# A change to a kernel

A Trainium2 kernel in Tile for eight cores. Each change is traced through the code before it is run; then its result is given, and at the end why.

## The inputs

From the reference program:

~~~python
kernel_name = 'mk_cond_resid_d1_seqx_r4_d7d879'
_drawn_inputs = setup_float32
def setup_float32(seed: int=0):
    np.random.seed(seed)
    _w = jnp.asarray
    def _rec_inputs():
        import jax
        import jax.numpy as jnp
        _rk = jax.random.key(0)
        x = -0.0005207 + 1.001 * jax.random.normal(jax.random.fold_in(_rk, 1), (16, 256, 256), jnp.float32)
        _lenS = 256 - jax.random.randint(jax.random.fold_in(_rk, 7), (16,), 0, max(1, 256 // 4) + 1, jnp.int32)
        _lenS2 = 256 - jax.random.randint(jax.random.fold_in(_rk, 8), (16,), 0, max(1, 256 // 4) + 1, jnp.int32)
        fside_Bx8_0 = jax.random.uniform(jax.random.fold_in(_rk, 11), (16, 8), jnp.float32, 0.0, 0.556406)
        condB_sharedgateprob = jax.random.uniform(jax.random.fold_in(_rk, 12), (16,), jnp.float32, 0.0, 0.794948)
        return (x, fside_Bx8_0, condB_sharedgateprob)
    x, fside_Bx8_0, condB_sharedgateprob = _rec_inputs()
    def _L0_cond_setup():
        import jax, jax.numpy as jnp
        import numpy as np
        E, B, S, D, F = (8, 2, 256, 256, 1024)
        key = jax.random.key(0)
        ks = jax.random.split(key, 9)
        sc_d = 1.0 / np.sqrt(D)
        sc_f = 1.0 / np.sqrt(F)
        hidden_states = jax.random.normal(ks[0], (B, S, D), dtype=jnp.float32)
        gating_probs = jax.nn.softmax(jax.random.normal(ks[1], (B, E), dtype=jnp.float32), axis=-1)
        shared_gate_prob = jax.nn.sigmoid(jax.random.normal(ks[2], (B, 1), dtype=jnp.float32))
        Wg = jax.random.normal(ks[3], (E, D, F), dtype=jnp.float32) * sc_d
        Wu = jax.random.normal(ks[4], (E, D, F), dtype=jnp.float32) * sc_d
        Wd = jax.random.normal(ks[5], (E, F, D), dtype=jnp.float32) * sc_f
        Sg = jax.random.normal(ks[6], (D, F), dtype=jnp.float32) * sc_d
        Su = jax.random.normal(ks[7], (D, F), dtype=jnp.float32) * sc_d
        Sd = jax.random.normal(ks[8], (F, D), dtype=jnp.float32) * sc_f
        return {'hidden_states': hidden_states, 'gating_probs': gating_probs, 'shared_gate_prob': shared_gate_prob, 'Wg': Wg, 'Wu': Wu, 'Wd': Wd, 'Sg': Sg, 'Su': Su, 'Sd': Sd}
    _L0_cond_all = _L0_cond_setup()
    _L0_cond_in = {k: v for k, v in _L0_cond_all.items() if k in ('Wg', 'Wu', 'Wd', 'Sg', 'Su', 'Sd')}
    del _L0_cond_all
    return {'x': x, 'fside_Bx8_0': fside_Bx8_0, 'condB_sharedgateprob': condB_sharedgateprob, 'L0_cond_Wg': _L0_cond_in['Wg'], 'L0_cond_Wu': _L0_cond_in['Wu'], 'L0_cond_Wd': _L0_cond_in['Wd'], 'L0_cond_Sg': _L0_cond_in['Sg'], 'L0_cond_Su': _L0_cond_in['Su'], 'L0_cond_Sd': _L0_cond_in['Sd']}
def setup_float32(seed=0):
    import zlib
    import numpy as np
    out = dict(_drawn_inputs(seed))
    spreads = {}
    factors = {}
    for name, (base, spread) in spreads.items():
        noise = np.random.default_rng([zlib.crc32(name.encode()), seed]).standard_normal(out[name].shape)
        drawn = base * np.exp(spread * noise) if base else spread * noise
        out[name] = jnp.asarray(drawn.astype(out[name].dtype))
    for name, factor in factors.items():
        out[name] = (out[name] * factor).astype(out[name].dtype)
    return out
def setup_inputs():
    return {k: jnp.asarray(v).astype(jnp.bfloat16) for k, v in setup_float32(0).items()}
~~~

## The kernel

This version passes the check below.

~~~python
from contextlib import ExitStack
from concourse import mybir, masks
from concourse.libnrt import PhysicalAddress, logical_to_physical_core_id
from concourse.kernels.custom_comms.operand import get_peer_info
BF = mybir.dt.bfloat16
F32 = mybir.dt.float32
ACT = mybir.ActivationFunctionType
ALU = mybir.AluOpType
ENG = mybir.EngineType
E, F, D = 9, 1024, 256
GROUPS = [list(range(8))]
QUARTERS = [slice(d, d + 64) for d in (0, 128, 64, 192)]
LAG = (5, 6)
TOKENS = (256, 192, 64)
H_SUMS = [[(9, 0, 2, 1), (10, 4, 5, 1)], [(11, 5, 7, 1), (12, 6, 8, 1)], [(13, 2, 6, 1), (14, 7, 8, 1)], [(15, 0, 1, -1),
          (16, 3, 4, -1)], [(17, 1, 10, 1)], [(18, 3, 9, 1)], [(19, 10, 9, 1)], [(20, 16, 12, -1)], [(21, 12, 5,
          -1)], [(22, 14, 2, -1)], [(23, 14, 15, 1)]]
W_SUMS = [[(6, 2, 3, -1), (7, 4, 5, -1)], [(8, 0, 4, 1), (9, 2, 5, 1)], [(10, 2, 4, 1), (11, 3, 5, 1)], [(12, 1, 6, 1)],
          [(13, 0, 7, 1)], [(14, 0, 12, -1)], [(15, 13, 1, -1)], [(16, 1, 3, -1)]]
PRODUCTS = [(17, 1), (11, 5), (18, 6), (19, 12), (20, 2), (21, 9), (13, 7), (5, 11), (12, 10), (22, 13), (23, 0), (9, 14),
            (2, 15), (10, 16), (14, 8)]
C_SUMS = [[15, 1, 9, 1], [16, 5, 15, 1], [17, 3, 13, -1], [18, 6, 16, 1], [19, 4, 14, -1], [20, 11, 17, 1], [21, 18, 20,
          1], [22, 19, 21, 1], [23, 12, 2, -1], [24, 16, 17, 1], [25, 19, 23, 1], [26, 24, 25, 1], [27, 8, 10,
          1], [28, 21, 27, -1], [29, 0, 1, 1], [30, 7, 13, 1], [31, 29, 30, -1], [32, 8, 14, 1], [33, 32, 18,
          -1], [34, 7, 12, -1], [35, 14, 15, -1], [36, 34, 35, 1]]
C_OUT = [(22, 1), (26, 1), (28, 1), (31, 1), (33, 1), (36, 1)]
POOL_GROUPS = (0, 1, 2, 3, 4, 5, 7, 9, 11)
LAG3 = 7
TAIL = 24
LEAD = 1
def input_shard_spec():
    s = ("core_a", "core_b", "hbm")
    return {"x": (s, None, None), "fside_Bx8_0": (s, None), "condB_sharedgateprob": (s,)}
def gather_to_rank0(tc, cc, pieces, waits):
    for arm in tc.SwitchCoreId([ENG.Pool, ENG.SP]):
        node = arm.pa.node_id
        base = arm.logical - arm.logical % 8
        r = arm.logical - base
        pa0 = PhysicalAddress.from_phys(logical_to_physical_core_id(base, node), node_id=node)
        if r:
            peer = get_peer_info(arm.pa, pa0)
            for sem, _, parts, _ in pieces:
                for src, dst in parts:
                    cc.remote_dma(dst(r), src, remote_sem=sem, local_sem=sem, pid=pa0.pnc,
                                  routing_id=pa0.rid, dma_engine_mask=peer.peer_dma_mask)
            for sem, _, parts, _ in pieces:
                cc.wait_inc(sem, bin(peer.peer_dma_mask).count("1") * len(parts),
                            acquire_for_writing=[src for src, _ in parts], block_collective=True)
        else:
            total = 0
            for k in range(1, 8):
                pk = PhysicalAddress.from_phys(logical_to_physical_core_id(base + k, node), node_id=node)
                total += bin(get_peer_info(pk, pa0).peer_dma_mask).count("1")
            for k, piece in enumerate(pieces):
                piece[3](True)
                if k == 0:
                    cc.wait_entry_barrier(synchronizes=[p[1] for p in pieces])
                for sem, sent in waits:
                    if sent[-1] is piece:
                        cc.wait_inc(sem, total * sum(len(p[2]) for p in sent), acquire=[p[1] for p in sent])
                        for p in sent:
                            p[3](False)
def kernel(tc, ins, outs):
    nc = tc.nc
    out = outs[0].rearrange("b s d -> (b s) d").rearrange("(r n) d -> n r d", r=8)
    xrows = ins["x"].rearrange("b s d -> (b s) d")
    x = ins["x"].rearrange("b s d -> (b s) d").rearrange("(q p) d -> p q d", p=128)
    Wg, Wu, Wd = ins["L0_cond_Wg"], ins["L0_cond_Wu"], ins["L0_cond_Wd"]
    Sg, Su, Sd = ins["L0_cond_Sg"], ins["L0_cond_Su"], ins["L0_cond_Sd"]
    with ExitStack() as ctx:
        const = ctx.enter_context(tc.sbuf_pool(name="const", bufs=1))
        work = ctx.enter_context(tc.sbuf_pool(name="work", bufs=3))
        pairs = ctx.enter_context(tc.sbuf_pool(name="pairs", bufs=3))
        keep = ctx.enter_context(tc.sbuf_pool(name="keep", bufs=1))
        pg = ctx.enter_context(tc.psum_pool(name="pg", bufs=3))
        pu = ctx.enter_context(tc.psum_pool(name="pu", bufs=3))
        pacc = ctx.enter_context(tc.psum_pool(name="pacc", bufs=2))
        xs = const.tile([128, 2, D], BF, name="xs")
        wg = [const.tile([128, 2, F], BF, name=f"wg{e}") for e in range(E)]
        wu = [const.tile([128, 2, F], BF, name=f"wu{e}") for e in range(E)]
        wdall = const.tile([128, 8 * E, D], BF, name="wdall")
        wd = [wdall[:, e * 8:(e + 1) * 8] for e in range(E)]
        gsrc = [(Wg[e] if e < 8 else Sg).rearrange("(c p) f -> p c f", p=128) for e in range(E)]
        usrc = [(Wu[e] if e < 8 else Su).rearrange("(c p) f -> p c f", p=128) for e in range(E)]
        dsrc = [(Wd[e] if e < 8 else Sd).rearrange("(c p) f -> p c f", p=128) for e in range(E)]
        gp = const.tile([128, 2, 8], BF, name="gp")
        sg = const.tile([128, 2], BF, name="sg")
        ident = const.tile([128, 128], BF, name="ident")
        warm = const.tile([128, 128], BF, name="warm")
        xq0 = const.tile([128, D], BF, name="xq0")
        xq1 = const.tile([128, 128], BF, name="xq1")
        every = [const.tile([128, 7, 2, D], BF, name=f"every{p}") for p in range(2)]
        every_q = [const.tile([32, 7, D], BF, name=f"every_q{i}") for i in range(2)]
        arrivals = (*every_q[::-1], *every[::-1])
        def load_gu(e, lo, hi):
            f = slice(lo * 128, hi * 128)
            nc.sync.dma_start(out=wg[e][:, :, f], in_=gsrc[e][:, :, f])
            nc.sync.dma_start(out=wu[e][:, :, f], in_=usrc[e][:, :, f])
        def load_d(e, lo, hi):
            nc.sync.dma_start(out=wd[e][:, lo:hi], in_=dsrc[e][:, lo:hi])
        xT = const.tile([128, 2, 2, 128], BF, name="xT")
        xT2 = const.tile([128, 2, 256], BF, name="xT2")
        with tc.manual_schedule(engines={ENG.SP, ENG.Pool, ENG.Activation}):
            nc.gpsimd.dma_start(out=gp[:].rearrange("p b e -> p (b e)"),
                                in_=ins["fside_Bx8_0"].rearrange("b e -> (b e)").partition_broadcast(128))
            nc.gpsimd.dma_start(out=sg[:], in_=ins["condB_sharedgateprob"][:].partition_broadcast(128))
            masks.make_identity(nc, ident[:])
            nc.sync.dma_start(out=xs[:, 0], in_=x[:, 0])
            load_gu(0, 0, 2)
            nc.sync.dma_start_transpose(out=xT[:, 1], in_=xrows[128:256])
            nc.vector.memset(warm[:], 0.0)
            nc.vector.memset(xq0[96:128], 0.0)
            nc.scalar.activation(out=wg[0][:, 0, 256:257], in_=warm[:, 0:1], func=ACT.Silu)
            nc.scalar.dma_start(out=wg[0][:, :, 256:512], in_=gsrc[0][:, :, 256:512])
            nc.scalar.dma_start(out=wu[0][:, :, 256:512], in_=usrc[0][:, :, 256:512])
            load_gu(0, 4, 6)
            load_gu(0, 6, 8)
            load_gu(1, 0, 2)
            load_d(0, 0, 4)
            load_gu(1, 2, 4)
            load_gu(1, 4, 6)
            load_d(0, 4, 8)
            load_gu(1, 6, 8)
            for e in range(2, 4):
                for c in range(0, 8, 4):
                    load_gu(e, c, c + 4)
                    load_d(e - 1, c, c + 4)
            for e in range(4, E + 1):
                for c in range(0, 8, 4 if e == 8 else 8):
                    if e < E:
                        load_gu(e, c, c + (4 if e == 8 else 8))
                for c in range(0, 8, 4):
                    load_d(e - 1, c, c + 4)
                if e == 6:
                    for q in range(2):
                        nc.sync.dma_start_transpose(out=xT2[:, :, q * 128:q * 128 + 128],
                                                    in_=xrows[256 + q * 128:384 + q * 128])
                    for q in range(1, 2):
                        nc.sync.dma_start(out=xs[:, q], in_=x[:, q])
                    nc.sync.dma_start(out=xq0[64:96], in_=xrows[448:480])
                    for dh in range(2):
                        nc.sync.dma_start(out=xq1[64 + dh * 32:96 + dh * 32],
                                          in_=xrows[480:512, dh * 128:(dh + 1) * 128])
        coef = const.tile([128, 2, E], F32, name="coef")
        om = const.tile([128, 2], F32, name="om")
        hsum, wsum, hpair, hsum3, wsum3 = {}, {}, {}, {}, {}
        NH, NW, PRE = len([op for ins in H_SUMS for op in ins]), len([op for ins in W_SUMS for op in ins]), 3
        sm = const.tile([128, 960], F32, name="sm")
        sm7 = sm[:, 0:896].rearrange("p (i t) -> p i t", t=128)
        sm15 = sm[:].rearrange("p (i t) -> p i t", t=64)
        r = [const.tile([128, 128], F32, name=f"r{i}") for i in range(4)]
        def sum_weights(w, v, eng):
            eng.tensor_add(out=w[:, :, 0:2], in0=v[:, :, :, 0:128], in1=v[:, :, :, 128:256])
            eng.tensor_sub(out=w[:, :, 2:4].rearrange("p i a d -> p i (a d)"), in0=v[:, :, 0], in1=v[:, :, 1])
            eng.tensor_add(out=w[:, :, 4], in0=v[:, :, 0, 0:128], in1=v[:, :, 1, 128:256])
        def sum_weights_half(n):
            if n % 2 == 0:
                wsum[-1] = pairs.tile([128, NW * 256], BF, name="wsum", bufs=2)
            w = wsum[-1][:, n % 2 * 1280:n % 2 * 1280 + 1280].rearrange("p (i k d) -> p i k d", i=2, k=5)
            e, c = divmod(n % 18 * 4, 8)
            sum_weights(w, wd[e][:, c:c + 4].rearrange("p (i j) d -> p i j d", j=2),
                        nc.vector)
            wsum[n] = w
        def sum_hidden_half(n):
            t = pairs.tile([128, 15 * 128], BF, name="hsum", bufs=3)[:, 0:1280].rearrange("p (i k d) -> p i k d", i=2, k=5)
            h, m = hpair[n], TOKENS[n // 18] // 2
            nc.vector.tensor_add(out=t[:, :, 0:2, 0:m], in0=h[:, :, 0].rearrange("p i (a d) -> p i a d", a=2),
                                 in1=h[:, :, 1].rearrange("p i (a d) -> p i a d", a=2))
            nc.vector.tensor_sub(out=t[:, :, 2:4, 0:m], in0=h[:, :, :, m:2 * m], in1=h[:, :, :, 0:m])
            nc.vector.tensor_add(out=t[:, :, 4, 0:m], in0=h[:, :, 0, 0:m], in1=h[:, :, 1, m:2 * m])
            hsum[n] = t
        def emit_sum(eng, ins, block, slot, base):
            def term(i):
                idx = [op[i] for op in ins]
                if len(idx) == 1:
                    return block(slice(idx[0], idx[0] + 1)) if idx[0] < base else slot(slice(idx[0] - base, idx[0] - base + 1))
                return block(slice(idx[0], idx[1] + 1, idx[1] - idx[0]))
            lo = ins[0][0] - base
            f = eng.tensor_add if ins[0][3] > 0 else eng.tensor_sub
            f(out=slot(slice(lo, lo + len(ins))), in0=term(1), in1=term(2))
        def weight_steps(g):
            if g == 3:
                w = keep.tile([128, 8 * E * TOKENS[2]], BF, name="h2")[:, 0:NW * 256]
            elif g in POOL_GROUPS:
                w = pairs.tile([128, NW * 256], BF, name="wpre", bufs=PRE)[:]
            else:
                w = pairs.tile([128, NW * 256], BF, name="wsum", bufs=2)[:]
            w = w.rearrange("p (i t d) -> p i t d", t=2, d=128)
            v = wdall[:, g * 6:g * 6 + 6].rearrange("p (t k) (j d) -> p (k j) t d", t=2, j=2)
            wsum3[g] = (v, w)
            for ins in W_SUMS:
                yield lambda ins=ins: emit_sum(nc.gpsimd if g in POOL_GROUPS else nc.vector, ins,
                                               lambda sl: v[:, sl], lambda sl: w[:, sl], 6)
        def hidden_sums(g):
            h = hpair[1, g][:].rearrange("p (t k) (i d) -> p (k i) t d", t=2, i=3)
            t = pairs.tile([128, NH * 128], BF, name="hsum", bufs=3)[:].rearrange("p (i t d) -> p i t d", t=2, d=64)
            hsum3[g] = (h, t)
            for ins in H_SUMS:
                emit_sum(nc.vector, ins, lambda sl: h[:, sl], lambda sl: t[:, sl], 9)
        def down_group(g, part):
            if g == part == 0:
                m_acc[1] = [pacc.tile([128, 8, 64], F32, name=f"m1{i}", tag="acc") for i in range(2)]
            todo = [(tr, m) for tr in range(2) for m in range(15)]
            (h, t), (v, w) = hsum3[g], wsum3[g]
            for tr, m in todo[part * 10:part * 10 + 10]:
                a, b = PRODUCTS[m]
                a = h[:, a, tr] if a < 9 else t[:, a - 9, tr]
                b = v[:, b, tr] if b < 6 else w[:, b - 6, tr]
                nc.tensor.matmul(m_acc[1][m // 8][:, m % 8], b, a, start=g + tr == 0 and m % 8 == 0,
                                 stop=g == 11 and tr == 1, skip_group_check=True)
        def take_group():
            for i in range(2):
                n = 8 - i
                nc.scalar.copy(out=sm15[:, 8 * i:8 * i + n], in_=m_acc[1][i][:, 0:n])
        def combine_group():
            csum = pairs.tile([128, NW * 128], F32, name="csum", tag="wsum", bufs=2)[:].rearrange("p (i t) -> p i t", t=64)
            def ref(i):
                return sm15[:, i] if i < 15 else csum[:, i - 15]
            for d, x0, x1, sign in C_SUMS:
                yield lambda: (nc.gpsimd.tensor_add if sign > 0 else nc.gpsimd.tensor_sub)(
                    out=ref(d), in0=ref(x0), in1=ref(x1))
            for k, (i, sign) in enumerate(C_OUT):
                t, d = divmod(k, 2)
                o = slice(t * 64, (t + 1) * 64)
                yield lambda: (nc.gpsimd.tensor_add if sign > 0 else nc.gpsimd.tensor_sub)(
                    out=yT[:, d, o], in0=xT2[:, d, o], in1=ref(i))
        def down_products(p, k):
            n, i = divmod(p * 36 + k, 2)
            e, c = divmod(k * 2, 8)
            m = TOKENS[p] // 2
            h, t, w = hpair[n][:, i], hsum[n][:, i, :, 0:m], wsum[n][:, i]
            ha, hb = h[:, 0, 0:m], h[:, 1, m:2 * m]
            ba, bb = wd[e][:, c, 0:128], wd[e][:, c + 1, 128:256]
            if k == 0:
                m_acc[p] = [pacc.tile([128, 4, 128], F32, name=f"m{p}{i}", tag="acc") for i in range(2)]
            for m1, (a, b) in enumerate(((t[:, 4], w[:, 4]), (hb, w[:, 2]), (t[:, 0], bb), (t[:, 3], w[:, 1]),
                                         (t[:, 1], ba), (ha, w[:, 3]), (t[:, 2], w[:, 0]))):
                dst = m_acc[p][m1 // 4][:, m1 % 4]
                if p:
                    dst, a, b = dst[:, 0:m], b, a
                nc.tensor.matmul(dst, a, b, start=k == 0 and m1 % 4 == 0, stop=k == 35, skip_group_check=True)
        m_acc = {}
        def take_products(p):
            m = 128 if p == 0 else TOKENS[p] // 2
            for i in range(2):
                n = 4 - i
                nc.scalar.copy(out=sm7[:, 4 * i:4 * i + n, 0:m], in_=m_acc[p][i][:, 0:n, 0:m])
        def combine_products(p, xb, yb):
            m = 128 if p == 0 else TOKENS[p] // 2
            m1, n4, m5, n7, m2, m3, m6 = [sm7[:, i, 0:m] for i in range(7)]
            c11, c12, c21, c22 = [t[:, 0:m] for t in r]
            v = w = nc.gpsimd
            yield lambda: v.tensor_sub(out=c11, in0=m1, in1=n4)
            yield lambda: w.tensor_add(out=c12, in0=m3, in1=m5)
            yield lambda: w.tensor_sub(out=c21, in0=m2, in1=n4)
            yield lambda: w.tensor_sub(out=c22, in0=m1, in1=m2)
            yield lambda: v.tensor_sub(out=c11, in0=c11, in1=m5)
            yield lambda: w.tensor_add(out=c22, in0=c22, in1=m3)
            yield lambda: w.tensor_add(out=yb(1, 0), in0=c21, in1=xb(1, 0))
            yield lambda: w.tensor_add(out=yb(0, 1), in0=c12, in1=xb(0, 1))
            yield lambda: v.tensor_sub(out=c11, in0=c11, in1=n7)
            yield lambda: w.tensor_add(out=c22, in0=c22, in1=m6)
            yield lambda: v.tensor_add(out=yb(0, 0), in0=c11, in1=xb(0, 0))
            yield lambda: w.tensor_add(out=yb(1, 1), in0=c22, in1=xb(1, 1))
        items = [(p, e, c0) for p in range(2) for e in range(E) for c0 in range(0, 8, 2)]
        items += [(2, e, c0) for e in range(E) for c0 in range(0, 8, 4)]
        b = [(2, e, c0) for e in range(E) for c0 in range(0, 8, 2)]
        state = {}
        def project(dst, w, it, q=None):
            p, e, c0 = it
            xt = (lambda k: xT[:, :, k], lambda k: xT2[:, k, 0:192], lambda k: xT2[:, k, 192:256])[p]
            if it == (0, 0, 0):
                for k in range(2):
                    for j in range(2):
                        nc.tensor.matmul(dst[:, j, q * 128:(q + 1) * 128], w[:, k, j * 128:(j + 1) * 128],
                                         xT[:, q, k], start=j + k + q == 0, stop=k == 1, skip_group_check=True)
                return
            for j in range(dst.shape[1]):
                for k in range(2):
                    nc.tensor.matmul(dst[:, j, :], w[:, k, (c0 + j) * 128:(c0 + j + 1) * 128],
                                     xt(k), start=k == 0, stop=k == 1)
        def gate_up(it):
            p, e, c0 = it
            n = TOKENS[p]
            g = pg.tile([128, 2, 256], F32, name="g")[:].rearrange("p j t -> p (j t)")
            u = pu.tile([128, 2, 256], F32, name="u")[:].rearrange("p j t -> p (j t)")
            s = work.tile([128, 2, 256], BF, name="s")[:].rearrange("p j t -> p (j t)")
            v = work.tile([128, 2, 256], BF, name="v")[:].rearrange("p j t -> p (j t)")
            g, u, s, v = [t[:, 0:(4 if p == 2 else 2) * n].rearrange("p (j t) -> p j t", t=n) for t in (g, u, s, v)]
            if it == (0, 0, 0):
                for q in range(2):
                    project(g, wg[e], it, q)
                    project(u, wu[e], it, q)
            else:
                project(g, wg[e], it)
            nc.scalar.activation(out=s, in_=g, func=ACT.Silu)
            if it != (0, 0, 0):
                project(u, wu[e], it)
            if p == 2:
                if "h2" not in state:
                    state["h2"] = keep.tile([128, 8 * E * TOKENS[2]], BF, name="h2")[:].rearrange("p (c t) -> p c t", t=TOKENS[2])
                h2 = state["h2"]
                h = h2[:, e * 8 + c0:e * 8 + c0 + 4]
                nc.vector.scalar_tensor_tensor(out=h, in0=u, scalar=coef[:, 1, e:e + 1], in1=s,
                                               op0=ALU.mult, op1=ALU.mult)
                for c in range(0, 4, 2):
                    state[p, e, c0 + c] = h[:, c:c + 2]
            else:
                k, i = divmod(c0 // 2 + e * 4, 2 + p)
                if i == 0 and p == 0:
                    hpair[k] = pairs.tile([128, 1152], BF, name="hpair", bufs=4)[:, 0:1024].rearrange(
                        "p (i j t) -> p i j t", i=2, j=2)
                elif i == 0:
                    hpair[1, k] = pairs.tile([128, 1152], BF, name="hpair", bufs=4)[:].rearrange("p (c t) -> p c t", t=192)
                h = hpair[1, k][:, 2 * i:2 * i + 2] if p else hpair[k][:, i]
                nc.scalar.activation(out=v, in_=u, func=ACT.Copy, scale=coef[:, p, e:e + 1])
                nc.vector.tensor_mul(out=h, in0=s, in1=v)
                if p and i == 2:
                    hidden_sums(k)
                elif p == 0 and i:
                    sum_hidden_half(k)
                    sum_weights_half(k)
                state[it] = h
        def down_by_fours(pair, acc, t):
            for i, it in enumerate(pair):
                p, e, c0 = it
                h = state[it]
                for j in range(2):
                    o = i * 64 + j * 32
                    nc.tensor.matmul(acc[o:o + 32, :], h[:, j, t:t + 32], wd[e][:, c0 + j, :],
                                     start=e == 0 and c0 < 4, stop=e == E - 1 and c0 >= 4, skip_group_check=True)
        def down_last_quarter(lo, hi, late, t):
            chunks = [(it, j) for it in b for j in range(2)]
            first, rest = chunks[:-TAIL], chunks[-TAIL:]
            n = len(first) // 2 - LEAD
            work = []
            for g in range(4):
                rows = slice(g * 32, (g + 1) * 32)
                dh = slice(g % 2 * 128, (g % 2 + 1) * 128)
                side = first[:n] if g < 2 else first[n:]
                work.append([((lo, hi)[g // 2][rows, :], c, dh, i == 0, i == len(side) - 1) for i, c in enumerate(side)]
                            + [(late[g // 2][rows, :], c, QUARTERS[g], i == 0, i == TAIL - 1)
                               for i, c in enumerate(rest)])
            busy = [0] * 4
            while any(work):
                g = min((g for g in range(4) if work[g]), key=lambda g: (busy[g], g))
                dst, ((p, e, c0), j), d, start, stop = work[g].pop(0)
                nc.tensor.matmul(dst, state[p, e, c0][:, j, t:t + 32], wd[e][:, c0 + j, d], start=start, stop=stop,
                                 skip_group_check=True)
                busy[g] += d.stop - d.start
        y = const.tile([128, 2, D], BF, name="y")
        yT = const.tile([128, 2, TOKENS[1]], BF, name="yT")
        y1 = const.tile([128, 2, D], BF, name="y1")
        def finish(cc, p, ys):
            ev = every[p]
            blocks = [(q, slice(0, min(128, TOKENS[p] - q * 128))) for q in range(2)]
            def store(own):
                for q, o in blocks:
                    rows = out[p * 256 + q * 128:p * 256 + q * 128 + o.stop]
                    if own:
                        nc.sync.dma_start(out=rows[:, 0], in_=ys[o, q])
                    else:
                        nc.sync.dma_start(out=rows[:, 1:8], in_=ev[o, :, q])
            if p == 0:
                parts = [(ys.rearrange("p q d -> p (q d)"), lambda r: ev[:, r - 1].rearrange("p q d -> p (q d)"))]
            else:
                parts = [(ys[o, q], lambda r, q=q, o=o: ev[o, r - 1, q]) for q, o in blocks]
            return cc.sems[p], ev[:].rearrange("p r q d -> p r (q d)"), parts, store
        def finish_third_quarter(cc, acc):
            part = work.tile([128, D], F32, name="part_q0", tag="s")[0:64]
            sums = [work.tile([128, D], F32, name=f"sum_q0{i}", tag="s")[0:32] for i in range(2)]
            yq = const.tile([32, D], BF, name="yq0")
            ev, rows = every_q[0], out[448:480]
            nc.vector.tensor_add(out=part, in0=acc[64:128], in1=xq0[64:128])
            for i in range(2):
                o = slice(i * 32, (i + 1) * 32)
                nc.vector.tensor_add(out=sums[i], in0=acc[o], in1=part[o])
            nc.vector.tensor_add(out=yq[:], in0=sums[0], in1=sums[1])
            def store(own):
                if own:
                    nc.gpsimd.dma_start(out=rows[:, 0], in_=yq[:])
                else:
                    nc.sync.dma_start(out=rows[:, 1:8], in_=ev[:])
            return cc.sems[2], ev[:], [(yq[:], lambda r: ev[:, r - 1])], store
        def fold_last_quarter(lo, hi):
            part = work.tile([128, 256], F32, name="part_q1", tag="v")[0:64, 0:128]
            early = work.tile([128, 256], F32, name="early_q1", tag="v")[:, 0:64]
            for c in range(0, 128, 64):
                nc.vector.tensor_add(out=part[:, c:c + 64], in0=hi[64:128, c:c + 64], in1=xq1[64:128, c:c + 64])
            for i in range(2):
                d = slice(i * 64, (i + 1) * 64)
                nc.vector.tensor_add(out=early[d], in0=lo[0:64, d], in1=part[:, d])
            return early
        def finish_last_quarter(cc, late, early):
            yq = const.tile([128, 64], BF, name="yq1")
            ev, rows = every_q[1], out[480:512]
            for i in range(2):
                rs = slice(i * 64, (i + 1) * 64)
                nc.vector.tensor_add(out=yq[rs], in0=late[i][rs], in1=early[rs])
            parts = [(yq[k * 32:(k + 1) * 32], d) for k, d in enumerate(QUARTERS)]
            own = work.tile([128, 512], BF, name="own_q1", tag="v")[0:32, 0:D]
            for src, d in parts:
                nc.vector.tensor_copy(out=own[:, d], in_=src)
            def store(mine):
                if mine:
                    nc.gpsimd.dma_start(out=rows[:, 0], in_=own)
                else:
                    nc.sync.dma_start(out=rows[:, 1:8], in_=ev[:])
            return cc.sems[3], ev[:], [(src, lambda r, d=d: ev[:, r - 1, d]) for src, d in parts], store
        with tc.manual_schedule(engines={ENG.PE, ENG.DVE, ENG.Activation}):
            dummy = pu.tile([128, 512], F32, name="dummy", tag="u")
            def warmup(n):
                for _ in range(n):
                    nc.tensor.matmul(dummy[:, 0:128], warm[:], warm[:], start=True, stop=True)
            warmup(17)
            for c in range(2):
                pt = pg.tile([128, 128], BF, name=f"pt{c}", tag="g")
                nc.tensor.transpose(pt[:], xs[:, 0, c * 128:(c + 1) * 128], ident[:])
                nc.vector.tensor_copy(out=xT[:, 0, c], in_=pt[:])
            warmup(3)
            nc.vector.tensor_scalar(out=om[:], in0=sg[:], scalar1=-1.0, scalar2=1.0, op0=ALU.mult, op1=ALU.add)
            for blk in range(2):
                nc.vector.tensor_scalar(out=coef[:, blk, 0:8], in0=gp[:, blk, :], scalar1=om[:, blk:blk + 1],
                                        scalar2=None, op0=ALU.mult)
            nc.vector.tensor_copy(out=coef[:, :, 8], in_=sg[:])
            combine = [combine_products(0, lambda t, d: xs[:, t, d * 128:(d + 1) * 128],
                                        lambda t, d: y[:, t, d * 128:(d + 1) * 128]),
                       combine_group()]
            for i, it in enumerate(items):
                gate_up(it)
                if it == (0, 7, 0):
                    for t in arrivals:
                        head = t[0:1].rearrange("p r q d -> p (r q d)") if len(t.shape) == 4 else \
                            t[0:1].rearrange("p r d -> p (r d)")
                        nc.gpsimd.tensor_copy(out=head[:, 0:1], in_=state[0, 7, 0][0:1, 0, 0:1])
                    cc = ctx.enter_context(tc.collective(replica_groups=GROUPS, sems=4,
                                                         shared_outs=[t[:] for t in arrivals]))
                k = i - LAG[0]
                if 0 <= k < 36:
                    down_products(0, k)
                if k == 35:
                    take_products(0)
                if k > 35:
                    for _ in range(2):
                        for step in combine[0]:
                            step()
                            break
                g, part = divmod(i - 36 - LAG3, 3)
                if 0 <= g < 12:
                    down_group(g, part)
                    if (g, part) == (11, 2):
                        take_group()
                if g >= 12:
                    for _ in range(4):
                        for step in combine[1]:
                            step()
                            break
                if it[0] == 0 and it[1] in (2, 3, 4, 5) and it[2] == 0:
                    for step in weight_steps(it[1] - 2):
                        step()
                if i >= 36 and (i - 36) % 3 == 1:
                    g = (i - 36) // 3 + 1
                    if g < 12 and g not in wsum3:
                        for step in weight_steps(g):
                            step()
                if i == 46:
                    first = finish(cc, 0, y[:])
                    gather_to_rank0(tc, cc, [first], [(first[0], [first])])
                if i == 60:
                    nc.tensor.addr_align(256, offset=250)
            pt = pg.tile([128, 2, D], BF, name="y1t", tag="g")
            for d in range(2):
                for t in range(0, TOKENS[1], 32):
                    o = t % 128
                    nc.tensor.transpose(pt[o:o + 32, t // 128, d * 128:(d + 1) * 128], yT[:, d, t:t + 32], ident[:])
            for q in range(2):
                o = slice(0, min(128, TOKENS[1] - q * 128))
                nc.scalar.copy(out=y1[o, q], in_=pt[o, q])
            second = finish(cc, 1, y1[:])
            gather_to_rank0(tc, cc, [second], [(second[0], [second])])
            acc = pacc.tile([128, D], F32, name="acc_q0", tag="acc")
            for i in range(0, 36, 2):
                down_by_fours(b[i:i + 2], acc, 0)
            third = finish_third_quarter(cc, acc)
            lo, hi = [pg.tile([128, 128], F32, name=f"acc_q1{n}", tag="g") for n in ("lo", "hi")]
            late = [pu.tile([128, 64], F32, name=f"acc_q1{n}", tag="u") for n in range(2)]
            down_last_quarter(lo, hi, late, 32)
            early = fold_last_quarter(lo, hi)
            last = finish_last_quarter(cc, late, early)
            nc.sync.clobber_nop(outs=[nc.sync.lower_ap(every[0][:])])
            gather_to_rank0(tc, cc, [third, last], [(p[0], [p]) for p in (third, last)])
~~~

## The check

Each version is built for the chip and then run in the instruction-level simulator with its race detector on. The run must end, and the outputs must be finite and agree with the reference within bounds. A version can fail by a data race, a semaphore race, a deadlock, NaN or inf, wrong values, a read of memory that it has not written, or a refusal by the build. The simulator fills memory that was never written with NaN and refuses most reads of bytes that still belong to an earlier tile. Tile gives a tile its slot at its first write; tiles of one tag take their slots in the order in which the code first writes them, while other ready work may be reordered; a deadlock over slots is found when the kernel is built.

## Change 1, to the kernel above

~~~diff
--- before.py
+++ after.py
@@ -19,11 +19,13 @@
           [(13, 0, 7, 1)], [(14, 0, 12, -1)], [(15, 13, 1, -1)], [(16, 1, 3, -1)]]
 PRODUCTS = [(17, 1), (11, 5), (18, 6), (19, 12), (20, 2), (21, 9), (13, 7), (5, 11), (12, 10), (22, 13), (23, 0), (9, 14),
             (2, 15), (10, 16), (14, 8)]
-C_SUMS = [[15, 1, 9, 1], [16, 5, 15, 1], [17, 3, 13, -1], [18, 6, 16, 1], [19, 4, 14, -1], [20, 11, 17, 1], [21, 18, 20,
-          1], [22, 19, 21, 1], [23, 12, 2, -1], [24, 16, 17, 1], [25, 19, 23, 1], [26, 24, 25, 1], [27, 8, 10,
-          1], [28, 21, 27, -1], [29, 0, 1, 1], [30, 7, 13, 1], [31, 29, 30, -1], [32, 8, 14, 1], [33, 32, 18,
-          -1], [34, 7, 12, -1], [35, 14, 15, -1], [36, 34, 35, 1]]
-C_OUT = [(22, 1), (26, 1), (28, 1), (31, 1), (33, 1), (36, 1)]
+C_SUMS = [(True, 15, 1, 9, 1), (False, 17, 3, 13, -1), (True, 19, 4, 14, -1), (False, 23, 12, 2, -1), (True, 16, 5, 15,
+          1), (False, 20, 11, 17, 1), (True, 27, 8, 10, 1), (False, 25, 19, 23, 1), (True, 18, 6, 16, 1),
+          (False, 24, 16, 17, 1), (True, 29, 0, 1, 1), (True, 21, 18, 20, 1), (False, 30, 7, 13, 1), (True, 32,
+          8, 14, 1), (False, 34, 7, 12, -1), (True, 35, 14, 15, -1), (False, 22, 19, 21, 1), (True, 26, 24, 25,
+          1), (False, 28, 21, 27, -1), (True, 31, 29, 30, -1), (False, 33, 32, 18, -1), (True, 36, 34, 35, 1),
+          (True, -1, 22, None, 1), (False, -2, 26, None, 1), (True, -3, 28, None, 1), (False, -4, 31, None, 1),
+          (True, -5, 33, None, 1), (False, -6, 36, None, 1)]
 POOL_GROUPS = (0, 1, 2, 3, 4, 5, 7, 9, 11)
 LAG3 = 7
 TAIL = 24
@@ -181,7 +183,7 @@
         def weight_steps(g):
             if g == 3:
                 w = keep.tile([128, 8 * E * TOKENS[2]], BF, name="h2")[:, 0:NW * 256]
-            elif g in POOL_GROUPS:
+            elif g in POOL_GROUPS and g != 4:
                 w = pairs.tile([128, NW * 256], BF, name="wpre", bufs=PRE)[:]
             else:
                 w = pairs.tile([128, NW * 256], BF, name="wsum", bufs=2)[:]
@@ -216,14 +218,15 @@
             csum = pairs.tile([128, NW * 128], F32, name="csum", tag="wsum", bufs=2)[:].rearrange("p (i t) -> p i t", t=64)
             def ref(i):
                 return sm15[:, i] if i < 15 else csum[:, i - 15]
-            for d, x0, x1, sign in C_SUMS:
-                yield lambda: (nc.gpsimd.tensor_add if sign > 0 else nc.gpsimd.tensor_sub)(
-                    out=ref(d), in0=ref(x0), in1=ref(x1))
-            for k, (i, sign) in enumerate(C_OUT):
-                t, d = divmod(k, 2)
-                o = slice(t * 64, (t + 1) * 64)
-                yield lambda: (nc.gpsimd.tensor_add if sign > 0 else nc.gpsimd.tensor_sub)(
-                    out=yT[:, d, o], in0=xT2[:, d, o], in1=ref(i))
+            for pool, d, x0, x1, sign in C_SUMS:
+                eng = nc.gpsimd if pool else nc.vector
+                f = eng.tensor_add if sign > 0 else eng.tensor_sub
+                if d >= 0:
+                    yield lambda: f(out=ref(d), in0=ref(x0), in1=ref(x1))
+                else:
+                    t, dh = divmod(-1 - d, 2)
+                    o = slice(t * 64, (t + 1) * 64)
+                    yield lambda: f(out=yT[:, dh, o], in0=xT2[:, dh, o], in1=ref(x0))
         def down_products(p, k):
             n, i = divmod(p * 36 + k, 2)
             e, c = divmod(k * 2, 8)
@@ -440,7 +443,7 @@
                     down_products(0, k)
                 if k == 35:
                     take_products(0)
-                if k > 35:
+                if k > 40:
                     for _ in range(2):
                         for step in combine[0]:
                             step()
@@ -451,7 +454,7 @@
                     if (g, part) == (11, 2):
                         take_group()
                 if g >= 12:
-                    for _ in range(4):
+                    for _ in range(3):
                         for step in combine[1]:
                             step()
                             break
@@ -459,11 +462,11 @@
                     for step in weight_steps(it[1] - 2):
                         step()
                 if i >= 36 and (i - 36) % 3 == 1:
-                    g = (i - 36) // 3 + 1
+                    g = (i - 36) // 3 + 4
                     if g < 12 and g not in wsum3:
                         for step in weight_steps(g):
                             step()
-                if i == 46:
+                if i == 52:
                     first = finish(cc, 0, y[:])
                     gather_to_rank0(tc, cc, [first], [(first[0], [first])])
                 if i == 60:
~~~

### Trace

1. The diff, in order.
   - `C_SUMS` becomes 28 tuples with an engine flag. It absorbs `C_OUT` as entries with negative `d`.
   - `weight_steps`: g=4 leaves tag `wpre` (bufs=PRE=3) for tag `wsum` (bufs=2).
   - `combine_group`: steps alternate between Pool and DVE. It touches `sm15`, `csum` (tag `wsum`), `xT2` and `yT`.
   - `if k > 40` replaces `k > 35`, so the combine of block 0 starts later.
   - `range(3)` replaces `range(4)` for `combine[1]`.
   - `g = (i - 36) // 3 + 4` replaces `+ 1`, so weight sums are emitted three groups earlier.
   - `i == 52` replaces `i == 46` for the first finish and gather.

2. `C_SUMS` order. Does any entry read a block before it is written? Indices below 15 are products copied by `take_group`. Later ones: 16 reads 15, 20 reads 17, 25 reads 19 and 23, 18 reads 16, 24 reads 16 and 17, 21 reads 18 and 20, 35 reads 15, 22 reads 19 and 21, 26 reads 24 and 25, 28 reads 21 and 27, 31 reads 29 and 30, 33 reads 32 and 18, 36 reads 34 and 35. Each operand stands earlier in the list. The outputs -1 to -6 read 22, 26, 28, 31, 33 and 36, all written before, and `divmod(-1 - d, 2)` gives k=0..5 as before. The old and new operand pairs and signs match.

3. Closures and engines in `combine_group`. `f`, `d`, `x0` are late bound, but each lambda is called right after its `yield`, before the generator advances. All operands are SBUF: `sm15` F32, `csum` F32, `xT2` and `yT` BF. Pool may touch these, and Tile adds the cross-engine waits. 22 blocks of 64 F32 fit `NW * 128` = 11*128 = 1408 = 22*64.

4. Step count. `items` has 36+36+18 = 90 entries. `g >= 12` begins at i=43+36=79, so i=79..89 is 11 trips of 3, which gives 33 calls for 28 steps. All are emitted before `yT` is transposed.

5. Combine of block 0. k>40 means i>=46, two steps a trip, 12 steps, so it ends at i=51. `finish(cc, 0, y[:])` at i=52 comes after all of `y` is written. `take_group`, which overwrites `sm`, comes at i=78. Closed.

6. The new lookahead. It fires at i=37, 40, 43, 46, 49, 52, 55, 58 with g=4, 5, 6, 7, 8, 9, 10, 11. Groups 0 to 3 are made in phase 0 by `weight_steps(it[1] - 2)`. Every group is thus made exactly once, and `wsum3[g]` exists before `down_group(g)` at i=43+3g.

7. Tag `wpre`, three slots. First holders: g=0, 1, 2 (g=3 uses `keep`). Then g=5 at i=40 needs g=0 released, whose reads are `down_group(0, ...)` at i=43..45. Is that a cycle? The g=5 sums are Pool instructions, and the manual schedule around the loop lists only PE, DVE and Activation. PE at 43..45 needs `hidden_sums(0)` (DVE, i=38) and g=0's old sums, not g=5's. Even with Pool in code order, it only idles meanwhile; the combine steps queued behind it come at i=46 on. g=7 at i=46 needs g=1 (i=46..48), g=9 at i=52 needs g=2 (i=49..51), and g=11 at i=58 needs g=5 (i=58..60). Each waits on PE work that needs only earlier Pool sums. No cycle here.

8. Tag `wsum`, two slots. In phase 0 `sum_weights_half(n)` opens a tile at n=0, 2, ..., 16, that is T0 to T8. T7 (n=14, 15) is read by `down_products` k=28..31, i=33..36. T8 (n=16, 17) is read for k=32..35, i=37..40. The next tiles in code order are g=4 (i=37), g=6 (i=43), g=8 (i=49), g=10 (i=55), then `csum`.
   - g=4 takes T7's slot, free after i=36.
   - g=6 takes T8's slot, free after i=40.
   - g=8 needs g=4 or g=6 released. g=4 is read by `down_group(4, ...)` at i=55, 56, 57, and g=6 at i=61, 62, 63.

9. Is the engine that opens g=8 one that must keep going before i=55? 8 is not in `POOL_GROUPS` (0, 1, 2, 3, 4, 5, 7, 9, 11), so `emit_sum` receives `nc.vector`. The enclosing block is `tc.manual_schedule(engines={ENG.PE, ENG.DVE, ENG.Activation})`, so DVE keeps code order. The first g=8 sum, emitted at i=49, stands in the DVE queue waiting for a slot.

10. What lies behind it on DVE? `hidden_sums(k)` runs when `i == 2` in `divmod(c0 // 2 + e * 4, 3)`, that is at loop index 36+3k+2. For k=4 this is loop index 50, after the g=8 sums at 49. `down_group(4, 0)` reads `hsum3[4]`, namely `h` and `t` written by DVE (`tensor_mul` and `hidden_sums`) at indices 48 to 50. So PE's group 4 products wait for DVE at index 50, DVE at index 50 waits behind g=8's first write at 49, and that write waits for the release of g=4's slot, which needs PE's products of group 4.

11. Could any slot escape open this? Both `wsum` slots are held by g=4 and g=6, both with pending readers at i=55 and i=61. Group 6 needs `hidden_sums(6)` at index 56, also behind the blocked write. Slots cannot be reused before all readers are done, and bufs is 2. In the old code the order was g=6 (i=52), g=8 (i=58), g=10 (i=64), and g=10 needed only g=6, whose readers are at i=61..63, already before it. The old code had no such inversion.

12. The same shape stands at g=10: emitted at i=55 on DVE, it needs another release, up to group 6 at i=63. The first cycle is at g=8.

13. Weighing. The combine reordering, the step counts and the moved finish close. The `wsum` slot cycle is certain under the kept DVE order and does not depend on timing. It would be found when the kernel is built, before any value or race is seen. The forecast is a deadlock over slots.

Verdict before the run: it deadlocks (chance of passing: 4 in 100).

### Result

The version deadlocked.

~~~text
concourse.bass_interp.DeadlockException: Deadlock detected!
Tile wsum_1643 (needed by I-1644, InstTensorTensor from kernel.py::182) is waiting for a slot of tag 'wsum' (without tag= or offset=, a tile's tag is its name) of pool 'pairs' (bufs=2); all of that tag's slots are held by wsum_1272, wsum_1441.
Tile s_3036 (needed by I-3042, InstActivation from kernel.py::299) is waiting for a slot of tag 's' (without tag= or offset=, a tile's tag is its name) of pool 'work' (bufs=3); all of that tag's slots are held by s_1654, s_1693, s_1721.
Tile wpre_3219 (needed by I-3220, InstTensorTensor from kernel.py::182) is waiting for a slot of tag 'wpre' (without tag= or offset=, a tile's tag is its name) of pool 'pairs' (bufs=3); all of that tag's slots are held by wpre_1362, wpre_1540, wpre_1744.
If the tiles on a line above must be live at the same time, raise bufs= for their tag or give some of them another tag.
Core 0, ins I-1645, InstTensorTensor from kernel.py::182 deadlocked waiting for instruction I-1644, InstTensorTensor from kernel.py::182 to start in instruction I-1645
Core 0, ins I-1646, InstTensorTensor from kernel.py::182 deadlocked waiting for instruction I-1645, InstTensorTensor from kernel.py::182 to start in instruction I-1646
Core 0, ins I-1650, InstTensorTensor from concourse/kernels
~~~

## Trying a fix

Steps 8 to 10 found this fault: `wsum_1643`, first written by I-1644, is group 8's tile; `wsum_1272` and `wsum_1441` are groups 4 and 6. `s_3036` waits because the DVE product that frees `s_1654` is queued behind I-1644. The `+ 4` is too early; step 12's group 10 needs the same cure.

~~~diff
--- before.py
+++ after.py
@@ -463,5 +463,5 @@
                         step()
                 if i >= 36 and (i - 36) % 3 == 1:
-                    g = (i - 36) // 3 + 4
+                    g = (i - 36) // 3 + 3
                     if g < 12 and g not in wsum3:
                         for step in weight_steps(g):
~~~

With `+ 3`, group 8 opens at i=52, behind `hidden_sums(4)` at 50. PE's group 4 ends at 57, where the three-slot tags need DVE products only up to 51. Group 10 at 58 has the same margin. Groups 4 to 11 are still made once, at i=40 to 61, before their products. The margin is one trip; the later mixed DVE and Pool combine and the gather at 52 have not run yet, so some risk remains. Chance of passing: 87 in 100.

The patched version passed the check.

The run confirms that `+ 3` cures the deadlock for the check, as forecast; the patched version was not run on a chip. It gives up one of the three groups of added lookahead and adds no wait. The cause states as fact which group each tile belongs to; the message prints no group, so this is a count of ids. That group 10 also needed moving was not tested alone. The code shows no other place to mend.

## Why change 1 failed

The deciding rule comes from the page's statement on slots and from the code: a tile's first write waits for a slot, and an engine listed in `tc.manual_schedule` keeps code order. So that write must stand behind all the work on its engine that the slot's last readers need. In the passing kernel `+ 1` put groups 6, 8 and 10 at i=52, 58 and 64; group 10 came after group 6's readers.

On a chip. The build stops while the instructions are being ordered, so no program exists and nothing reaches a chip.

The trace in hindsight. The forecast was right. Steps 8 to 10 decided it, and their numbers hold: i=55..57, 61..63 and 50.

One minor step is false. Step 1 says "steps alternate between Pool and DVE"; entries 29 and 21 are both `True`, as are 36 and -1.

Step 12's second cycle, group 10 at i=55, follows from the code, but no run tested it alone; the patched version emits group 10 at i=58. Step 7's `wpre` waits form no cycle of their own. Steps 2 to 5 are supported by the pass, as those lines remain. Step 6's count holds for the failing version; in the patched version groups 4 to 11 come one firing later, at i=40 to 61.

To carry over. When a change emits a tile's first write earlier on an engine kept in code order, list the tag's holders and check that the last read of the tile whose slot it takes needs nothing queued behind that write on the same engine.
